# Top-two expert mixture combined with a gated recurrent layer and MLP

A Trainium2 kernel in raw Bass, and a series of changes to it. Each change is traced through the code, then its result is given.

The kernel runs in blocks. `normalise_and_route` normalises rows, assigns each to two experts and splits the expert weights into high and low parts; `experts` runs `T` tiles of 128 gathered rows through two products; `prepare_weights` splits the remaining weights; `recurrent_and_mix` runs a software pipeline over row blocks. In `experts`, GpSimd gathers rows, PE transposes and multiplies, ScalarE makes high parts and the ReLU, VectorE makes low parts, squares and copies, and SP stores. PSUM and SBUF slots alternate by `n % 2` or by `RING`, and counting semaphores order the hand-overs between engines within a block. In `recurrent_and_mix` each engine executes `period(p, par)` in its own order, with a loop for the middle blocks and straight code at both ends. Waits are absolute counts, so each producer must make exactly the number of increments that its consumers assume.

## The inputs

The reference program's inputs, by name, type and shape:

~~~text
L0_attn_x: float32 [8, 1024, 256]
L0_attn_gamma1: float32 [256]
L0_attn_W_in: float32 [768, 256]
L0_attn_conv_w: float32 [384, 1, 4]
L0_attn_conv_b: float32 [384]
L0_attn_W_gates: float32 [768, 384]
L0_attn_b_gates: float32 [768]
L0_attn_forget_base: float32 [384]
L0_attn_W_out: float32 [256, 384]
L0_attn_gamma2: float32 [256]
L0_attn_W_grow: float32 [1024, 256]
L0_attn_W_shrink: float32 [256, 512]
L0_ffn_router_w: float32 [8, 256]
L0_ffn_w1: float32 [8, 256, 512]
L0_ffn_w2: float32 [8, 512, 256]
~~~

## The kernel

This version passes the check below. Parts that the changes do not touch are left out, as marked.

~~~python
from contextlib import ExitStack
import concourse.bass as bass
from concourse import mybir
P = 128
F32 = mybir.dt.float32
F32R = mybir.dt.float32r
BF16 = mybir.dt.bfloat16
U32 = mybir.dt.uint32
I32 = mybir.dt.int32
ALU = mybir.AluOpType
ACT = mybir.ActivationFunctionType
AX_X = mybir.AxisListType.X
ds = bass.ds
LN_EPS = 1e-5
BETA_EPS = 1e-6
ALPHA_LOG_SCALE = -8.0
BIG = 3.0e38
GROUP = 4
class Chain:
    def __init__(self, eng, sem):
        self.eng, self.sem, self.n, self.base = eng, sem, 0, None
    def link(self, ins):
        ins.then_inc(self.sem, 1)
        self.n += 1
        self.eng.wait_ge(self.sem, self.n if self.base is None else self.base + self.n)
    def repeat(self, i, first, per_turn):
        self.base = (i - first) * per_turn
        self.mark = self.n
# ... lines 29 to 32 left out
def normalise_and_route(nc, sb, t, x, router_w, w1, w2, xn_dram):
    N, D = x.shape
    E, _, H = w1.shape
    NT = N // P
    NG = NT // GROUP
    KD, KH = D // P, H // P
    GC = GROUP * P
    T = t["tiles"]
    WD = KD * H
# ... lines 42 to 45 left out
    with ExitStack() as ctx:
        def sem(name):
            return ctx.enter_context(nc.semaphore(name))
        def tile(name, shape, dt=F32):
            return ctx.enter_context(nc.sbuf_tensor(name, shape, dt))
# ... lines 51 to 115 left out
        xT_ps = ctx.enter_context(nc.psum_tensor("xT_ps", [P, 2, KD, GC], F32))
        lg_ps = ctx.enter_context(nc.psum_tensor("lg_ps", [P, 2, GC], F32))
        pf_ps = ctx.enter_context(nc.psum_tensor("pf_ps", [P, 2, NT * E], F32))
        ident = t["ident"]
        block = ctx.enter_context(nc.Block())
        TURNS = NG // 2
        @block.sync
        def _(sp):
            def group_of(view, g):
                return view[g] if isinstance(g, int) else view[ds(g, 1)].rearrange("o p q d -> (o p) q d")
            def expert_in(i):
                for src, dst, landed in ((w1_v, stage1, w1_in), (w2_v, stage2, w2_in)):
# ... lines 128 to 130 left out
                    sp.dma_start(dst[:].rearrange("p (k n) -> p k n", k=s.shape[1]), s).then_inc(landed, 16)
            def turn(i, last):
                for j in range(2):
                    g = 2 * i + j
# ... lines 135 to 148 left out
            for j in range(2):
                sp.wait_ge(xn_stored[j], 16 * TURNS)
        @block.gpsimd
        def _(pool):
            pool.iota(row_f[:], pattern=[[1, P]], base=0, channel_multiplier=0, allow_small_or_imprecise_dtypes=True)
            pool.iota(col_f[:], pattern=[[0, 1]], base=0, channel_multiplier=1, allow_small_or_imprecise_dtypes=True)
            pool.iota(iota_e[:], pattern=[[1, E]], base=-E, channel_multiplier=0, allow_small_or_imprecise_dtypes=True)
            pool.iota(iota_cap[:], pattern=[[P, NT]], base=0, channel_multiplier=0, allow_small_or_imprecise_dtypes=True)
            pool.iota(iota_a[:], pattern=[[1, T]], base=0, channel_multiplier=0, allow_small_or_imprecise_dtypes=True)
            pool.iota(iota_ab[:], pattern=[[1, T]], base=0, channel_multiplier=0, allow_small_or_imprecise_dtypes=True)
            pool.iota(iota_b[:], pattern=[[1, P]], base=0, channel_multiplier=0, allow_small_or_imprecise_dtypes=True)
            pool.iota(iota_t[:], pattern=[[1, NT]], base=0, channel_multiplier=0, allow_small_or_imprecise_dtypes=True)
            pool.memset(ones[:], 1.0)
            pool.memset(zeros_nt[:], 0.0)
            pool.memset(eps[:], LN_EPS).then_inc(pool_const, 1)
            def split_low(i, first):
                for n, (stage, landed) in enumerate(((stage1, w1_in), (stage2, w2_in))):
                    pool.wait_ge(w_hi, 2 * i + n + 1)
                    at = ds(i * 2 * WD + n * WD, WD)
                    pool.tensor_tensor(t["w_lo"][:, at], stage[:], t["w_hi"][:, at].bitcast(F32),
                                       ALU.subtract).then_inc(w_lo, 1)
            with pool.Fori(0, E) as i:
                split_low(i, False)
        @block.scalar
        def _(act):
            def deviations(g, j, first):
# ... lines 175 to 178 left out
                act.activation(sv[:, j], mv[:, j, :, 1], ACT.Sqrt).then_inc(std_ready, 1)
            def turn(i, first, last):
                for j in range(2):
                    g = 2 * i + j
# ... lines 183 to 191 left out
                    act.wait_ge(landed, 16 * (i + 1))
                    act.activation(t["w_hi"][:, ds(i * 2 * WD + j * WD, WD)], stage[:], ACT.Copy).then_inc(w_hi, 1)
            act.wait_ge(pool_const, 1)
            deviations(0, 0, True)
# ... lines 196 to 202 left out
        def _(pe):
            pe.wait_ge(small_in, 16)
            pe.wait_ge(dve_const, 1)
            for k in range(KD):
                tr = pe.transpose(pf_ps[:, 0, k * E:(k + 1) * E], rrow[:, k * P:(k + 1) * P], ident[0:E, 0:E])
            tr.then_inc(rT_psum, 1)
            def transposes(g, j, first):
                pe.wait_ge(xn_ready, g + 1)
                if not first:
                    pe.wait_ge(xT_ready, g - 1)
                for k in range(KD):
                    for q in range(GROUP):
                        tr = pe.transpose(xT_ps[:, j, k, q * P:(q + 1) * P], xn[:, j, q, k * P:(k + 1) * P], ident[:])
                tr.then_inc(xT_psum, 1)
            def logits(g, j, copied):
                pe.wait_ge(xT_ready, g + 1)
# ... lines 219 to 256 left out
        def _(dve):
            ch = Chain(dve, dve_chain)
            dve.wait_ge(pool_const, 1)
            dve.tensor_scalar(ident[:], row_f[:], col_f[:], None, ALU.is_equal).then_inc(dve_const, 1)
            dve.tensor_scalar(tri[:], row_f[:], col_f[:], None, ALU.is_gt)
            def stats(g, i, j):
# ... lines 263 to 327 left out
            dve.tensor_tensor(chosen[:], oh[0][:], oh[1][:], ALU.add).then_inc(chosen_ready, 1)
            dve.tensor_tensor(ix[:], best[1][:], best[0][:], ALU.subtract).then_inc(score_gap, 1)
            dve.wait_ge(prefix_psum, 1)
            ch.link(dve.tensor_copy(tot[:], pf_ps[:, 1].rearrange("p (t e) -> p e t", e=E)))
# ... lines 332 to 382 left out
def experts(nc, t, xn_dram, y_dram, raw_loads):
    T = t["tiles"]
    D = xn_dram.shape[1]
    KD = D // P
    H = t["H"]
    KH = H // P
    WD = KD * H
    E = t["E"]
    RING = 4
    with ExitStack() as ctx:
        def sem(name):
            return ctx.enter_context(nc.semaphore(name))
        def tile(name, shape, dt=F32):
            return ctx.enter_context(nc.sbuf_tensor(name, shape, dt))
        idx = [tile(f"idx{n}", [P, 1], U32) for n in range(RING)]
# ... lines 398 to 407 left out
        x_ps = ctx.enter_context(nc.psum_tensor("x_ps", [P, 2, 512], F32))
        h_ps = ctx.enter_context(nc.psum_tensor("h_ps", [P, 2, 512], F32))
        hT_ps = ctx.enter_context(nc.psum_tensor("hT_ps", [P, 2, 512], F32))
        y_ps = ctx.enter_context(nc.psum_tensor("y_ps", [P, 2, 512], F32))
# ... lines 412 to 420 left out
        TURNS = T // RING
        assert T % RING == 0
        @block.gpsimd
        def _(pool):
            def pick(a, n, i):
                if not (isinstance(i, int) and i == 0):
                    pool.wait_ge(gathered[n], 16 * i)
                pool.tensor_copy(idx[n][:], t["token_of_slot"][:, ds(a, 1)]).then_inc(idx_ready, 1)
            def gather(a, n, i):
                if not (isinstance(i, int) and i == 0):
                    pool.wait_ge(x_turned, a - RING + 1)
                pool.wait_ge(idx_ready, a + 1)
                pool.tensor_tensor(spare[:, n:n + 1], minus_half[:], minus_half[:], ALU.add)
                pool.indirect_dma_start(xg[n][:], None, xn_dram,
                                        bass.IndirectOffsetOnAxis(ap=idx[n][:], axis=0)).then_inc(gathered[n], 16)
            pool.memset(minus_half[:], -0.5)
            pick(0, 0, 0)
            for n in range(RING):
                pick(n + 1, (n + 1) % RING, (n + 1) // RING)
                gather(n, n, 0)
            with pool.Fori(1, TURNS - 1) as i:
                for n in range(RING):
                    pick(RING * i + n + 1, (n + 1) % RING, i + (n + 1) // RING)
                    gather(RING * i + n, n, i)
            for n in range(RING):
                if n + 1 < RING:
                    pick(T - RING + n + 1, n + 1, TURNS - 1)
                gather(T - RING + n, n, TURNS - 1)
        @block.tensor
        def _(pe):
            def turn_x(a, n, i):
                pe.wait_ge(gathered[n % RING], 16 * (i + n // RING + 1))
                if not (isinstance(a, int) and a < 2):
                    pe.wait_ge(x_lo_ready, a - 1)
                for k in range(KD):
                    tr = pe.transpose(x_ps[:, n % 2, k * P:(k + 1) * P], xg[n % RING][:, k * P:(k + 1) * P], ident[:])
                tr.then_inc(x_turned, 1)
            def weights_of(a):
                return pe.value_load(t["tile_expert"][0:1, ds(a, 1)], min_val=0, max_val=(E - 1) * 2 * WD)
            def first_product(a, n, start):
                pe.wait_ge(x_lo_ready, a + 1)
                if not (isinstance(a, int) and a < 2):
                    pe.wait_ge(h2_ready, a - 1)
                for k in range(KD):
                    at = ds(start + k * H, H)
                    xs = slice(k * P, (k + 1) * P)
                    out = h_ps[:, n % 2, 0:H]
                    pe.matmul(out, x_hi[:, n % 2, xs], w_hi[:, at], start=(k == 0), stop=False)
                    pe.matmul(out, x_hi[:, n % 2, xs], w_lo[:, at], start=False, stop=False)
                    mm = pe.matmul(out, x_lo[:, n % 2, xs], w_hi[:, at], start=False, stop=(k == KD - 1))
                mm.then_inc(h_done, 1)
            def turn_h(a, n):
                pe.wait_ge(h2_ready, a + 1)
                if not (isinstance(a, int) and a < 2):
                    pe.wait_ge(h_lo_ready, a - 1)
                for k in range(KH):
                    tr = pe.transpose(hT_ps[:, n % 2, k * P:(k + 1) * P], h2[:, n % 2, k * P:(k + 1) * P], ident[:])
                tr.then_inc(h_turned, 1)
            def second_product(a, n, start):
                pe.wait_ge(h_lo_ready, a + 1)
                if not (isinstance(a, int) and a < 2):
                    pe.wait_ge(y_copied, a - 1)
                for k in range(KH):
                    at = ds(start + WD + k * D, D)
                    hs = slice(k * P, (k + 1) * P)
                    out = y_ps[:, n % 2, 0:D]
                    pe.matmul(out, h_hi[:, n % 2, hs], w_hi[:, at], start=(k == 0), stop=False)
                    pe.matmul(out, h_hi[:, n % 2, hs], w_lo[:, at], start=False, stop=False)
                    mm = pe.matmul(out, h_lo[:, n % 2, hs], w_hi[:, at], start=False, stop=(k == KH - 1))
                mm.then_inc(y_done, 1)
            def step(a, n, i):
                last = isinstance(a, int) and a + 1 >= T
                this = weights_of(a)
                after = None if last else weights_of(a + 1)
                if not (isinstance(a, int) and a + 2 >= T):
                    turn_x(a + 2, n + 2, i)
                turn_h(a, n)
                if not last:
                    first_product(a + 1, n + 1, after)
                second_product(a, n, this)
            turn_x(0, 0, 0)
            turn_x(1, 1, 0)
            first_product(0, 0, weights_of(0))
            for n in range(RING):
                step(n, n, 0)
            with pe.Fori(1, TURNS - 1) as i:
                for n in range(RING):
                    step(RING * i + n, n, i)
            for n in range(RING):
                step(T - RING + n, n, TURNS - 1)
        @block.scalar
        def _(act):
            def high_x(a, n):
                act.wait_ge(x_turned, a + 1)
                if not (isinstance(a, int) and a < 2):
                    act.wait_ge(h_done, a - 1)
                act.activation(x_hi[:, n % 2], x_ps[:, n % 2, 0:D], ACT.Copy).then_inc(x_hi_ready, 1)
            def relu_h(a, n):
                act.wait_ge(h_done, a + 1)
                if not (isinstance(a, int) and a < 2):
                    act.wait_ge(h2_ready, a - 1)
                act.activation(relu[:, n % 2], h_ps[:, n % 2, 0:H], ACT.Relu).then_inc(relu_ready, 1)
            def high_h(a, n):
                act.wait_ge(h_turned, a + 1)
                if not (isinstance(a, int) and a < 2):
                    act.wait_ge(y_done, a - 1)
                act.activation(h_hi[:, n % 2], hT_ps[:, n % 2, 0:H], ACT.Copy).then_inc(h_hi_ready, 1)
            def step(a, n):
                if not (isinstance(a, int) and a + 2 >= T):
                    high_x(a + 2, n + 2)
                high_h(a, n)
                if not (isinstance(a, int) and a + 1 >= T):
                    relu_h(a + 1, n + 1)
# ... lines 534 to 544 left out
        def _(dve):
            def low_x(a, n):
                dve.wait_ge(x_hi_ready, a + 1)
                if not (isinstance(a, int) and a < 2):
                    dve.wait_ge(h_done, a - 1)
                dve.tensor_tensor(x_lo[:, n % 2], x_ps[:, n % 2, 0:D], x_hi[:, n % 2].bitcast(F32),
                                  ALU.subtract).then_inc(x_lo_ready, 1)
            def square(a, n):
                dve.wait_ge(relu_ready, a + 1)
                if not (isinstance(a, int) and a < 2):
                    dve.wait_ge(h_turned, a - 1)
                dve.tensor_tensor(h2[:, n % 2], h_ps[:, n % 2, 0:H], relu[:, n % 2], ALU.mult).then_inc(h2_ready, 1)
            def low_h(a, n):
                dve.wait_ge(h_hi_ready, a + 1)
                if not (isinstance(a, int) and a < 2):
                    dve.wait_ge(y_done, a - 1)
                dve.tensor_tensor(h_lo[:, n % 2], hT_ps[:, n % 2, 0:H], h_hi[:, n % 2].bitcast(F32),
                                  ALU.subtract).then_inc(h_lo_ready, 1)
            def copy_y(a, n, i):
                dve.wait_ge(y_done, a + 1)
                if not (isinstance(i, int) and i == 0):
                    dve.wait_ge(y_stored[n], 16 * i)
                dve.tensor_copy(y_sb[:, n], y_ps[:, n % 2, 0:D]).then_inc(y_copied, 1)
            def step(a, n, i):
                if not (isinstance(a, int) and a + 2 >= T):
                    low_x(a + 2, n + 2)
                low_h(a, n)
                if not (isinstance(a, int) and a + 1 >= T):
                    square(a + 1, n + 1)
                copy_y(a, n, i)
# ... lines 575 to 585 left out
        def _(sp):
            for dst, src in raw_loads:
                sp.dma_start(dst, src).then_inc(raw_in, 16)
            def store(a, n):
                sp.wait_ge(y_copied, a + 1)
                sp.dma_start(y_dram[ds(a * P, P), :], y_sb[:, n]).then_inc(y_stored[n], 16)
            for n in range(RING):
                store(n, n)
            with sp.Fori(1, TURNS) as i:
                for n in range(RING):
                    store(RING * i + n, n)
            for n in range(RING):
                sp.wait_ge(y_stored[n], 16 * TURNS)
            sp.wait_ge(raw_in, 16 * len(raw_loads))
def weight_plan(D, HID, GHID):
# ... lines 601 to 606 left out
def prepare_weights(nc, t):
    plan, total = t["plan"], t["plan_columns"]
    raw, w_hi, w_lo, ident = t["raw"], t["wa_hi"], t["wa_lo"], t["ident"]
    BANKS, PER = 4, 512 // P
# ... lines 611 to 618 left out
    with ExitStack() as ctx:
        w_ps = ctx.enter_context(nc.psum_tensor("w_ps", [P, BANKS, 512], F32))
        turned = ctx.enter_context(nc.semaphore("w_turned"))
        hi_done = ctx.enter_context(nc.semaphore("w_hi_done"))
        lo_done = ctx.enter_context(nc.semaphore("w_lo_done"))
        rate = ctx.enter_context(nc.semaphore("rate"))
        absf = ctx.enter_context(nc.sbuf_tensor("absf", [P, 3], F32))
        ex = ctx.enter_context(nc.sbuf_tensor("ex", [P, 3], F32))
        z = ctx.enter_context(nc.sbuf_tensor("z", [P, 3], F32))
        z2 = ctx.enter_context(nc.sbuf_tensor("z2", [P, 3], F32))
        poly = ctx.enter_context(nc.sbuf_tensor("poly", [P, 3], F32))
        chain = ctx.enter_context(nc.semaphore("dve_chain_2b"))
        block = ctx.enter_context(nc.Block())
        @block.tensor
        def _(pe):
            for n in range(batches):
                if n >= BANKS:
                    pe.wait_ge(lo_done, n - BANKS + 1)
                for q in range(PER):
                    at = blocks[n * PER + q]
                    tr = pe.transpose(w_ps[:, n % BANKS, q * P:(q + 1) * P], raw[:, at:at + P], ident[:])
                tr.then_inc(turned, 1)
        @block.scalar
        def _(act):
            act.activation(absf[:], t["forget_base"][:], ACT.Abs).then_inc(rate, 1)
            act.wait_ge(rate, 1)
            act.activation(ex[:], absf[:], ACT.Exp, scale=-1.0).then_inc(rate, 1)
            for n in range(batches):
                act.wait_ge(turned, n + 1)
                act.activation(w_hi[:, n * 512:(n + 1) * 512], w_ps[:, n % BANKS], ACT.Copy).then_inc(hi_done, 1)
        @block.vector
        def _(dve):
            ch = Chain(dve, chain)
            dve.wait_ge(rate, 2)
            ch.link(dve.tensor_scalar(z[:], ex[:], 2.0, None, ALU.add))
            ch.link(dve.reciprocal(z2[:], z[:]))
            ch.link(dve.tensor_tensor(z[:], ex[:], z2[:], ALU.mult))
            ch.link(dve.tensor_tensor(z2[:], z[:], z[:], ALU.mult))
            ch.link(dve.tensor_scalar(poly[:], z2[:], 1.0 / 17, 1.0 / 15, ALU.mult, ALU.add))
            for odd in (13, 11, 9, 7, 5, 3, 1):
                ch.link(dve.tensor_tensor(poly[:], poly[:], z2[:], ALU.mult))
                ch.link(dve.tensor_scalar(poly[:], poly[:], 1.0 / odd, None, ALU.add))
            ch.link(dve.tensor_tensor(poly[:], poly[:], z[:], ALU.mult))
            ch.link(dve.tensor_scalar(z[:], t["forget_base"][:], 0.0, None, ALU.max))
            ch.link(dve.scalar_tensor_tensor(poly[:], poly[:], 2.0, z[:], ALU.mult, ALU.add))
            ch.link(dve.tensor_scalar(t["log_rate"][:], poly[:], ALPHA_LOG_SCALE, None, ALU.mult))
            for n in range(batches):
                dve.wait_ge(hi_done, n + 1)
                at = slice(n * 512, (n + 1) * 512)
                dve.tensor_tensor(w_lo[:, at], w_ps[:, n % BANKS], w_hi[:, at].bitcast(F32),
                                  ALU.subtract).then_inc(lo_done, 1)
            dve.wait_ge(lo_done, batches)
def recurrent_and_mix(nc, t, x, xn_dram, y_dram, out, blocks_per_batch):
    N, D = x.shape
    B = GROUP * P
    NB = N // B
    plan = t["plan"]
    KD = D // P
    KV = plan["gates"][2]
    KG = plan["shrink"][2]
    HALO = 3
# ... lines 680 to 686 left out
    def real(b):
        return not isinstance(b, int) or 0 <= b < NB
    with ExitStack() as ctx:
        def sem(name):
            return ctx.enter_context(nc.semaphore(name))
        def tile(name, shape, dt=F32):
            return ctx.enter_context(nc.sbuf_tensor(name, shape, dt))
# ... lines 694 to 726 left out
        A_ps = ctx.enter_context(nc.psum_tensor("A_ps", [P, 4, 512], F32))
        T_ps = ctx.enter_context(nc.psum_tensor("T_ps", [P, KD, 512], F32))
        O_ps = ctx.enter_context(nc.psum_tensor("O_ps", [P, 2, 512], F32))
# ... lines 730 to 750 left out
        block = ctx.enter_context(nc.Block())
        def run(eng, period, chain=None):
            for p in range(4):
                period(p, p % 2)
            n0 = chain.n if chain else 0
            period(4, 0)
            period(5, 1)
            per_turn = chain.n - n0 if chain else 0
            with eng.Fori(3, NB // 2 - 1) as i:
                if chain:
                    chain.repeat(i, 3, per_turn)
                period(2 * i, 0)
                period(2 * i + 1, 1)
            if chain:
                chain.end_turn(NB // 2 - 4, per_turn)
            for p in range(NB - 2, NB + 3):
                period(p, p % 2)
        @block.sync
        def _(sp):
            def load_xn(b):
                if real(b):
                    room(sp, xr_ready, b)
                    sp.dma_start(xn_t[:], rows(xn_dram, b)).then_inc(xn_in, 16)
            def period(p, par):
                if real(p - 3):
                    room(sp, out_done, p - 3)
                    sp.dma_start(x_t[:], rows(x, p - 3)).then_inc(x_in, 16)
                load_xn(p + 1)
                if real(p - 1):
                    room(sp, out_mult, p - 2)
                    sp.dma_start(x2[:, 1 - par], rows(xn_dram, p - 1)).then_inc(x2_in[1 - par], 16)
                if real(p - 3):
                    sp.wait_ge(out_done, p - 2)
                    sp.dma_start(rows(out, p - 3), mix[:]).then_inc(out_stored, 16)
            load_xn(0)
            run(sp, period)
            sp.wait_ge(out_stored, 16 * NB)
        @block.tensor
        def _(pe):
            def product(out, lhs_hi, lhs_lo, rhs_hi, rhs_lo, first, last):
                pe.matmul(out, lhs_hi, rhs_hi, start=first, stop=False)
                pe.matmul(out, lhs_hi, rhs_lo, start=False, stop=False)
# ... lines 793 to 807 left out
            def turn(src, done):
                for k in range(KD):
                    for q in range(GROUP):
                        tr = pe.transpose(T_ps[:, k, q * P:(q + 1) * P], src[:, q, k * P:(k + 1) * P], ident[:])
                tr.then_inc(done, 1)
            def turn_x(b):
                if real(b):
                    pe.wait_ge(xr_ready, b + 1)
                    room(pe, x2_lo_ready, b - 2)
                    room(pe, x_lo_ready, b)
                    turn(scaled, x_turned)
            def s1(b, ns):
                if not real(b):
                    return
                for n in ns:
                    if n == 0:
                        pe.wait_ge(x_lo_ready, b + 1)
                    if n < 4:
                        room(pe, sig_done, 2 * KV * (b - 1) + 3 + n)
                    else:
                        pe.wait_ge(v_copied, KV * b + n - 3)
                    channels("in", (n + KV) % (2 * KV), n % 4, xT_hi, xT_lo).then_inc(in_done, 1)
            def s2(b, ms):
                if not real(b):
                    return
                for m in ms:
                    if m == 0:
                        pe.wait_ge(v_lo_ready, KV * (b + 1))
                        pe.wait_ge(gate_done, KV * (b + 1))
                    if m < 4:
                        if real(b - 2):
                            pe.wait_ge((gelu2_done, gv_ready)[m % 2], KG * (b - 2) + 3 + m // 2)
                    else:
                        pe.wait_ge(sig_done, 2 * KV * b + m - 3)
                    channels("gates", m, (m + 2) % 4, v_hi, v_lo).then_inc(g_done, 1)
            def s3(b):
# ... lines 844 to 846 left out
                for q in range(GROUP):
# ... lines 848 to 850 left out
                    if q % 2:
                        mm.then_inc(hawk_done, 1)
            def s4(b):
                if real(b):
                    pe.wait_ge(x2r_ready, b + 1)
                    pe.wait_ge(x_lo_ready, min(b + 3, NB) if isinstance(b, int) else b + 3)
                    turn(scaled, x2_turned)
            def s5(b):
# ... lines 859 to 861 left out
                for n in range(2 * KG):
                    c, half = n // 2, n % 2
                    if n >= 4:
                        pe.wait_ge((gelu2_done, gv_ready)[half], KG * b + c - 1)
                    elif not real(b + 2):
                        if n == 0:
# ... lines 868 to 872 left out
                    else:
                        pe.wait_ge(gate_done, KV * (b + 2) + n)
                    channels("grow", c + half * KG, (n + 2) % 4, x2T_hi, x2T_lo).then_inc(grow_done, 1)
            def s6(b):
                if not real(b):
                    return
                pe.wait_ge(gv_lo_ready, KG * (b + 1))
                for q in range(GROUP):
                    if q % 2 == 0:
                        pe.wait_ge(hawk_added, min(2 * b + q // 2 + 3, 2 * NB) if isinstance(b, int) else 2 * b + q // 2 + 3)
                    mm = tokens("shrink", q, gv_hi, gv_lo)
                    if q % 2:
                        mm.then_inc(mlp_done, 1)
            def period(p, par):
                s1(p, range(0, KV))
                s4(p - 2)
                s1(p, range(KV, 2 * KV))
                s5(p - 2)
                s2(p, range(0, 4))
                turn_x(p + 1)
                s2(p, range(4, 2 * KV))
                s3(p - 1)
                s6(p - 2)
            turn_x(0)
            run(pe, period)
        @block.scalar
        def _(act):
            def high_x(b):
                if real(b):
                    act.wait_ge(x_turned, b + 1)
                    room(act, in_done, 2 * KV * b)
                    for k in range(KD):
                        ins = act.activation(xT_hi[:, k], T_ps[:, k], ACT.Copy, scale=t["gamma1"][:, k:k + 1])
                    ins.then_inc(x_hi_ready, 1)
            def copy_v(b):
                for c in range(KV):
                    act.wait_ge(in_done, 2 * KV * b + c + 1)
                    room(act, conv_done, KV * (b - 1) + c + 1)
                    act.activation(vraw[:, c, HALO:], A_ps[:, c % 4], ACT.Copy).then_inc(v_copied, 1)
            def gelu_gate(b, par):
                for c in range(KV):
                    act.wait_ge(in_done, 2 * KV * b + KV + c + 1)
                    room(act, gh_ready, KV * (b - 2) + c + 1)
                    act.activation(gate[:, par, c], A_ps[:, (KV + c) % 4], ACT.Gelu).then_inc(gate_done, 1)
            def high_v(b, c):
                if real(b):
                    act.wait_ge(conv_done, KV * b + c + 1)
                    room(act, g_done, 2 * KV * b)
                    act.activation(v_hi[:, c], vc[:, c], ACT.Copy).then_inc(v_hi_ready, 1)
            def high_x2(b):
                act.wait_ge(x2_turned, b + 1)
# ... lines 924 to 932 left out
            def high_gv(b, c):
                if real(b):
                    act.wait_ge(gv_ready, KG * b + c + 1)
                    room(act, mlp_done, 2 * b)
                    act.activation(gv_hi[:, c], gv[:, c % 2], ACT.Copy).then_inc(gv_hi_ready, 1)
            def gates(b, ms):
                if not real(b):
                    return
                for m in ms:
                    act.wait_ge(g_done, 2 * KV * b + m + 1)
                    dst = sigf[:, m] if m < KV else inj[:, m - KV]
                    if m < KV:
                        room(act, alpha_ready, KV * b)
                    else:
                        room(act, scan_done, KV * (b - 1) + m - KV + 1)
                    act.activation(dst, A_ps[:, (m + 2) % 4], ACT.Sigmoid,
                                   bias=t["b_gates"][:, m:m + 1]).then_inc(sig_done, 1)
            def high_gh(b):
                if real(b):
                    for c in range(KV):
                        act.wait_ge(gh_ready, KV * b + c + 1)
                        room(act, hawk_done, 2 * b)
                        act.activation(gh_hi[:, c], beta_h[:, c], ACT.Copy).then_inc(gh_hi_ready, 1)
            def decay(b):
                for c in range(KV):
# ... lines 958 to 965 left out
            def period(p, par):
                def squares(b, bpar):
                    if real(b):
                        act.wait_ge(hawk_added, 2 * b + 2)
                        act.wait_ge(x_turned, min(b + 3, NB) if isinstance(b, int) else b + 3)
                        for q in range(GROUP):
                            ins = act.activation(scaled[:, q], x2[:, bpar, q], ACT.Square, accum_out=n2[:, q:q + 1])
                        ins.then_inc(n2_ready, 1)
                b = p - 2
                if real(p):
                    copy_v(p)
                if real(b):
                    high_x2(b)
                if real(p):
                    gelu_gate(p, par)
                high_v(p, 0)
                gelu(b, 0)
                high_v(p, 1)
                gelu(b, 1)
                high_gv(b, 0)
                high_v(p, 2)
                gelu(b, 2)
                high_gv(b, 1)
                gelu(b, 3)
                high_gv(b, 2)
                high_gv(b, 3)
                gates(p, range(0, KV))
                high_x(p + 1)
                high_gh(p - 1)
                gates(p, range(KV, 2 * KV))
                if real(b):
                    act.wait_ge(moe_ready, b + 1)
                    room(act, out_stored, 16 * b)
                    act.activation(mix[:], ya[:], ACT.Sigmoid).then_inc(sg_ready, 1)
                if real(p):
                    decay(p)
                squares(p - 1, 1 - par)
                if real(p):
                    for c in range(KV):
                        act.wait_ge(om_ready, KV * p + c + 1)
                        act.activation(beta_h[:, c], beta_h[:, c], ACT.Sqrt, bias=beta_eps[:]).then_inc(beta_ready, 1)
            act.wait_ge(const_ready, 1)
            high_x(0)
            run(act, period)
        @block.vector
        def _(dve):
            ch = Chain(dve, dve_chain)
            dve.memset(beta_eps[:], BETA_EPS)
            dve.memset(minus_half[:], -0.5)
            ch.link(dve.memset(vraw[:, :, 0:HALO], 0.0))
            dve.memset(hlast[:], 0.0).then_inc(const_ready, 1)
            def scale_x(b):
                if real(b):
                    dve.wait_ge(xn_in, 16 * (b + 1))
                    room(dve, x2_turned, b - 2)
                    room(dve, x_turned, b)
                    for q in range(GROUP):
                        ins = dve.tensor_scalar(scaled[:, q], xn_t[:, q], t["r1"][:, ds(GROUP * b + q, 1)],
                                                None, ALU.mult)
                    ins.then_inc(xr_ready, 1)
            def low(b, gamma, hi, lo, hi_ready, lo_ready, used, value):
# ... lines 1027 to 1031 left out
                ins.then_inc(lo_ready, 1)
            def low_x(b):
                if real(b):
                    low(b, t["gamma1"], xT_hi, xT_lo, x_hi_ready, x_lo_ready, in_done, 2 * KV * b)
            def convolve(b, par, c):
                if real(b):
                    dve.wait_ge(v_copied, KV * b + c + 1)
                    room(dve, xg1_ready, KV * (b - 1) + c + 1)
                    room(dve, v_lo_ready, KV * (b - 1) + c + 1)
                    ch.link(dve.tensor_scalar(vc[:, c], vraw[:, c, 0:B], t["conv_w"][:, c, 0:1], t["conv_b"][:, c:c + 1],
                                              ALU.mult, ALU.add))
                    for k in range(1, HALO + 1):
                        ch.link(dve.scalar_tensor_tensor(vc[:, c], vraw[:, c, k:k + B], t["conv_w"][:, c, k:k + 1],
                                                         vc[:, c], ALU.mult, ALU.add))
                    if par == 0:
                        ins = dve.tensor_copy(vraw[:, c, 0:HALO], vraw[:, c, B:B + HALO])
                    else:
                        ins = dve.memset(vraw[:, c, 0:HALO], 0.0)
                    ins.then_inc(conv_done, 1)
            def mixture(b):
                for n in range(2):
                    dve.wait_ge(y_in[n], 16 * GROUP * (b + 1))
                for q in range(GROUP):
                    ins = dve.tensor_scalar(ya[:, q], ya[:, q], t["wts"][:, 0, ds(GROUP * b + q, 1)], None, ALU.mult)
                ch.link(ins)
                for q in range(GROUP):
                    ins = dve.scalar_tensor_tensor(ya[:, q], yb[:, q], t["wts"][:, 1, ds(GROUP * b + q, 1)], ya[:, q],
                                                   ALU.mult, ALU.add)
                ins.then_inc(moe_ready, 1)
            def low_v(b, c):
                if real(b):
                    dve.wait_ge(v_hi_ready, KV * b + c + 1)
                    room(dve, g_done, 2 * KV * b)
                    dve.tensor_tensor(v_lo[:, c], vc[:, c], v_hi[:, c].bitcast(F32),
                                      ALU.subtract).then_inc(v_lo_ready, 1)
            def add_mlp(b, par):
                for n in range(2):
                    dve.wait_ge(mlp_done, 2 * b + n + 1)
                    xs = x2[:, par, 2 * n:2 * n + 2].rearrange("p q d -> p (q d)")
                    dve.tensor_tensor(xs, O_ps[:, n], xs, ALU.add).then_inc(mlp_added, 1)
            def add_hawk(b, par):
                dve.wait_ge(x2_in[par], 16 * (b // 2 + 1) if isinstance(b, int) else (b - par) * 8 + 16)
                for n in range(2):
                    dve.wait_ge(hawk_done, 2 * b + n + 1)
                    xs = x2[:, par, 2 * n:2 * n + 2].rearrange("p q d -> p (q d)")
                    dve.tensor_tensor(xs, O_ps[:, n], xs, ALU.add).then_inc(hawk_added, 1)
            def recur(b, par):
                for c in range(KV):
                    dve.wait_ge(xg_ready, KV * b + c + 1)
# ... lines 1081 to 1085 left out
                for c in range(KV):
                    dve.wait_ge(scan_done, KV * b + c + 1)
                    dve.wait_ge(gate_done, KV * b + c + 1)
                    dve.tensor_tensor(beta_h[:, c], gate[:, par, c], beta_h[:, c], ALU.mult).then_inc(gh_ready, 1)
            def low_gh(b):
                for c in range(KV):
                    dve.wait_ge(gh_hi_ready, KV * b + c + 1)
                    room(dve, hawk_done, 2 * b)
                    dve.tensor_tensor(gh_lo[:, c], beta_h[:, c], gh_hi[:, c].bitcast(F32),
                                      ALU.subtract).then_inc(gh_lo_ready, 1)
            def multiply(b, c):
                if real(b):
# ... lines 1098 to 1102 left out
            def low_gv(b, c):
                if real(b):
                    dve.wait_ge(gv_hi_ready, KG * b + c + 1)
                    room(dve, mlp_done, 2 * b)
                    dve.tensor_tensor(gv_lo[:, c], gv[:, c % 2], gv_hi[:, c].bitcast(F32),
                                      ALU.subtract).then_inc(gv_lo_ready, 1)
            def period(p, par):
                b = p - 2
                convolve(p, par, 0)
                if real(b):
                    low(b, t["gamma2"], x2T_hi, x2T_lo, x2_hi_ready, x2_lo_ready, grow_done, 2 * KG * b)
                convolve(p, par, 1)
                low_v(p, 0)
                convolve(p, par, 2)
                multiply(b, 0)
                low_v(p, 1)
                multiply(b, 1)
                low_gv(b, 0)
                low_v(p, 2)
                multiply(b, 2)
                low_gv(b, 1)
                multiply(b, 3)
                low_gv(b, 2)
                low_gv(b, 3)
                scale_x(p + 1)
                if real(p - 1):
                    recur(p - 1, 1 - par)
                low_x(p + 1)
                if real(p - 1):
                    low_gh(p - 1)
                if real(b):
                    mixture(b)
                if real(p - 1):
                    add_hawk(p - 1, 1 - par)
                if real(p):
                    for c in range(KV):
                        dve.wait_ge(a2_ready, KV * p + c + 1)
                        dve.tensor_scalar(beta_h[:, c], beta_h[:, c], -1.0, 1.0, ALU.mult, ALU.add).then_inc(om_ready, 1)
                if real(p - 1):
                    dve.wait_ge(r2_ready, p)
                    for q in range(GROUP):
                        ins = dve.tensor_scalar(scaled[:, q], x2[:, 1 - par, q], r2[:, q:q + 1], float(D) ** 0.5,
                                                ALU.mult, ALU.mult)
                    ins.then_inc(x2r_ready, 1)
                if real(b):
                    add_mlp(b, par)
            scale_x(0)
            low_x(0)
            run(dve, period, ch)
        @block.gpsimd
        def _(pool):
            def period(p, par):
                b = p - 1
                if real(b):
                    for c in range(KV):
# ... lines 1158 to 1160 left out
                if real(p - 3):
                    e = p - 3
                    pool.wait_ge(gated, e + 1)
                    pool.wait_ge(mlp_added, 2 * e + 2)
                    pool.tensor_tensor(mix[:], mix[:], x2[:, 1 - par], ALU.mult).then_inc(out_mult, 1)
                    pool.wait_ge(out_mult, e + 1)
                    pool.wait_ge(x_in, 16 * (e + 1))
# ... lines 1168 to 1175 left out
                if real(b):
# ... lines 1177 to 1180 left out
                    for n in range(2):
                        room(pool, y_in[n], 16 * GROUP * b)
                    pool.tensor_copy(yidx[:], t["slots"][:, :, ds(GROUP * b, GROUP)]).then_inc(yidx_ready, 1)
                    pool.wait_ge(yidx_ready, b + 1)
                    pool.tensor_tensor(spare[:], minus_half[0:1, 0:1], minus_half[0:1, 0:1], ALU.add)
# ... lines 1186 to 1192 left out
def build(nc, x, gamma1, W_in, conv_w, conv_b, W_gates, b_gates, forget_base, W_out, gamma2, W_grow, W_shrink,
          router_w, w1, w2, out, xn_dram, y_dram):
    batches, S, D = x.shape
    N = batches * S
    E, _, H = w1.shape
    HID, GHID = W_out.shape[1], W_shrink.shape[1]
    T = 2 * N // P + E
    T = -(-T // 4) * 4
    xf = x.rearrange("b s d -> (b s) d")
    of = out.rearrange("b s d -> (b s) d")
    plan, columns = weight_plan(D, HID, GHID)
    with ExitStack() as ctx:
        def keep(name, shape, dt=F32):
            return ctx.enter_context(nc.sbuf_tensor(name, shape, dt))
# ... lines 1207 to 1220 left out
        t["raw_in"] = ctx.enter_context(nc.semaphore("raw_in"))
        ctx.enter_context(nc.allow_non_contiguous_dma(reason="small vectors, one element a partition"))
        with ExitStack() as moe:
            WE = E * 2 * (D // P) * H
            t["w_hi"] = moe.enter_context(nc.sbuf_tensor("w_hi", [P, WE], F32R))
            t["w_lo"] = moe.enter_context(nc.sbuf_tensor("w_lo", [P, WE], F32R))
            normalise_and_route(nc, None, t, xf, router_w, w1, w2, xn_dram)
            t["raw"] = moe.enter_context(nc.sbuf_tensor("raw", [P, columns], F32))
# ... lines 1229 to 1242 left out
INPUTS = ["L0_attn_x", "L0_attn_gamma1", "L0_attn_W_in", "L0_attn_conv_w", "L0_attn_conv_b", "L0_attn_W_gates",
          "L0_attn_b_gates", "L0_attn_forget_base", "L0_attn_W_out", "L0_attn_gamma2", "L0_attn_W_grow",
          "L0_attn_W_shrink", "L0_ffn_router_w", "L0_ffn_w1", "L0_ffn_w2"]
def kernel(**inputs):
# ... lines 1247 to 1251 left out
    for name in INPUTS:
        a = np.ascontiguousarray(inputs[name])
        arrays[f"in_{name}"] = a
        args.append(nc.dram_tensor(f"in_{name}", a.shape, mybir.dt.from_np(a.dtype), kind="ExternalInput").ap())
    b, s, d = inputs["L0_attn_x"].shape
    e = inputs["L0_ffn_w1"].shape[0]
    tiles = -(-(2 * b * s // P + e) // 4) * 4
    out = nc.dram_tensor("out_0", (b, s, d), F32, kind="ExternalOutput").ap()
    xn_dram = nc.dram_tensor("xn_rows", (b * s, d), F32, kind="Internal").ap()
    y_dram = nc.dram_tensor("y_rows", (tiles * P, d), F32, kind="Internal").ap()
    build(nc, *args, out, xn_dram, y_dram)
    r = run_bass_kernel_spmd(nc, [arrays], core_ids=[0])
    return r.results[0]["out_0"]
~~~

## The check

Each version is built for the chip and then run in the instruction-level simulator with its race detector on. The run must end, and the outputs must be finite and agree with the reference within bounds. A version can fail by a data race (a PSUM bank conflict among them), a semaphore race, a deadlock, NaN or inf, wrong values, a read of memory that it has not written, or a refusal by the build. The simulator fills memory that was never written with NaN and refuses most reads of bytes that still belong to an earlier tile.

## Change 1, to the kernel above

This one passes the check and is taken as given; some later changes start from it.

~~~diff
--- before.py
+++ after.py
@@ -16,6 +16,7 @@
 ALPHA_LOG_SCALE = -8.0
 BIG = 3.0e38
 GROUP = 4
+RING = 8
 class Chain:
     def __init__(self, eng, sem):
         self.eng, self.sem, self.n, self.base = eng, sem, 0, None
@@ -388,7 +389,6 @@
     KH = H // P
     WD = KD * H
     E = t["E"]
-    RING = 4
     with ExitStack() as ctx:
         def sem(name):
             return ctx.enter_context(nc.semaphore(name))
@@ -455,8 +455,12 @@
                 for k in range(KD):
                     tr = pe.transpose(x_ps[:, n % 2, k * P:(k + 1) * P], xg[n % RING][:, k * P:(k + 1) * P], ident[:])
                 tr.then_inc(x_turned, 1)
-            def weights_of(a):
-                return pe.value_load(t["tile_expert"][0:1, ds(a, 1)], min_val=0, max_val=(E - 1) * 2 * WD)
+            def weights_of(a, count):
+                _, starts = nc.values_load_multi_w_load_instructions(
+                    t["tile_expert"][0:1, ds(a, count)], engines=[mybir.EngineType.PE],
+                    min_val=0, max_val=(E - 1) * 2 * WD,
+                    skip_runtime_bounds_check_because="block 1 caps the expert at E - 1")
+                return starts
             def first_product(a, n, start):
                 pe.wait_ge(x_lo_ready, a + 1)
                 if not (isinstance(a, int) and a < 2):
@@ -471,16 +475,18 @@
                 mm.then_inc(h_done, 1)
             def turn_h(a, n):
                 pe.wait_ge(h2_ready, a + 1)
-                if not (isinstance(a, int) and a < 2):
-                    pe.wait_ge(h_lo_ready, a - 1)
+                if not (isinstance(a, int) and a < 1):
+                    pe.wait_ge(h_lo_ready, 2 * a)
                 for k in range(KH):
-                    tr = pe.transpose(hT_ps[:, n % 2, k * P:(k + 1) * P], h2[:, n % 2, k * P:(k + 1) * P], ident[:])
+                    part, at = k // (KH // 2), k % (KH // 2) * P
+                    tr = pe.transpose(hT_ps[:, part, at:at + P], h2[:, n % 2, k * P:(k + 1) * P], ident[:])
                 tr.then_inc(h_turned, 1)
             def second_product(a, n, start):
-                pe.wait_ge(h_lo_ready, a + 1)
                 if not (isinstance(a, int) and a < 2):
                     pe.wait_ge(y_copied, a - 1)
                 for k in range(KH):
+                    if k % (KH // 2) == 0:
+                        pe.wait_ge(h_lo_ready, 2 * a + k // (KH // 2) + 1)
                     at = ds(start + WD + k * D, D)
                     hs = slice(k * P, (k + 1) * P)
                     out = y_ps[:, n % 2, 0:D]
@@ -488,26 +494,27 @@
                     pe.matmul(out, h_hi[:, n % 2, hs], w_lo[:, at], start=False, stop=False)
                     mm = pe.matmul(out, h_lo[:, n % 2, hs], w_hi[:, at], start=False, stop=(k == KH - 1))
                 mm.then_inc(y_done, 1)
-            def step(a, n, i):
+            def step(a, n, i, starts):
                 last = isinstance(a, int) and a + 1 >= T
-                this = weights_of(a)
-                after = None if last else weights_of(a + 1)
                 if not (isinstance(a, int) and a + 2 >= T):
                     turn_x(a + 2, n + 2, i)
                 turn_h(a, n)
                 if not last:
-                    first_product(a + 1, n + 1, after)
-                second_product(a, n, this)
+                    first_product(a + 1, n + 1, starts[n + 1])
+                second_product(a, n, starts[n])
             turn_x(0, 0, 0)
             turn_x(1, 1, 0)
-            first_product(0, 0, weights_of(0))
+            starts = weights_of(0, RING + 1)
+            first_product(0, 0, starts[0])
             for n in range(RING):
-                step(n, n, 0)
+                step(n, n, 0, starts)
             with pe.Fori(1, TURNS - 1) as i:
+                starts = weights_of(RING * i, RING + 1)
                 for n in range(RING):
-                    step(RING * i + n, n, i)
+                    step(RING * i + n, n, i, starts)
+            starts = weights_of(T - RING, RING)
             for n in range(RING):
-                step(T - RING + n, n, TURNS - 1)
+                step(T - RING + n, n, TURNS - 1, starts)
         @block.scalar
         def _(act):
             def high_x(a, n):
@@ -524,7 +531,8 @@
                 act.wait_ge(h_turned, a + 1)
                 if not (isinstance(a, int) and a < 2):
                     act.wait_ge(y_done, a - 1)
-                act.activation(h_hi[:, n % 2], hT_ps[:, n % 2, 0:H], ACT.Copy).then_inc(h_hi_ready, 1)
+                for part, half in enumerate((slice(0, H // 2), slice(H // 2, H))):
+                    act.activation(h_hi[:, n % 2, half], hT_ps[:, part, 0:H // 2], ACT.Copy).then_inc(h_hi_ready, 1)
             def step(a, n):
                 if not (isinstance(a, int) and a + 2 >= T):
                     high_x(a + 2, n + 2)
@@ -555,11 +563,12 @@
                     dve.wait_ge(h_turned, a - 1)
                 dve.tensor_tensor(h2[:, n % 2], h_ps[:, n % 2, 0:H], relu[:, n % 2], ALU.mult).then_inc(h2_ready, 1)
             def low_h(a, n):
-                dve.wait_ge(h_hi_ready, a + 1)
                 if not (isinstance(a, int) and a < 2):
                     dve.wait_ge(y_done, a - 1)
-                dve.tensor_tensor(h_lo[:, n % 2], hT_ps[:, n % 2, 0:H], h_hi[:, n % 2].bitcast(F32),
-                                  ALU.subtract).then_inc(h_lo_ready, 1)
+                for part, half in enumerate((slice(0, H // 2), slice(H // 2, H))):
+                    dve.wait_ge(h_hi_ready, 2 * a + part + 1)
+                    dve.tensor_tensor(h_lo[:, n % 2, half], hT_ps[:, part, 0:H // 2], h_hi[:, n % 2, half].bitcast(F32),
+                                      ALU.subtract).then_inc(h_lo_ready, 1)
             def copy_y(a, n, i):
                 dve.wait_ge(y_done, a + 1)
                 if not (isinstance(i, int) and i == 0):
~~~

## Change 2, on top of change 1

~~~diff
--- before.py
+++ after.py
@@ -16,7 +16,6 @@
 ALPHA_LOG_SCALE = -8.0
 BIG = 3.0e38
 GROUP = 4
-RING = 8
 class Chain:
     def __init__(self, eng, sem):
         self.eng, self.sem, self.n, self.base = eng, sem, 0, None
@@ -389,6 +388,7 @@
     KH = H // P
     WD = KD * H
     E = t["E"]
+    RING = 4
     with ExitStack() as ctx:
         def sem(name):
             return ctx.enter_context(nc.semaphore(name))
@@ -475,18 +475,16 @@
                 mm.then_inc(h_done, 1)
             def turn_h(a, n):
                 pe.wait_ge(h2_ready, a + 1)
-                if not (isinstance(a, int) and a < 1):
-                    pe.wait_ge(h_lo_ready, 2 * a)
+                if not (isinstance(a, int) and a < 2):
+                    pe.wait_ge(h_lo_ready, a - 1)
                 for k in range(KH):
-                    part, at = k // (KH // 2), k % (KH // 2) * P
-                    tr = pe.transpose(hT_ps[:, part, at:at + P], h2[:, n % 2, k * P:(k + 1) * P], ident[:])
+                    tr = pe.transpose(hT_ps[:, n % 2, k * P:(k + 1) * P], h2[:, n % 2, k * P:(k + 1) * P], ident[:])
                 tr.then_inc(h_turned, 1)
             def second_product(a, n, start):
+                pe.wait_ge(h_lo_ready, a + 1)
                 if not (isinstance(a, int) and a < 2):
                     pe.wait_ge(y_copied, a - 1)
                 for k in range(KH):
-                    if k % (KH // 2) == 0:
-                        pe.wait_ge(h_lo_ready, 2 * a + k // (KH // 2) + 1)
                     at = ds(start + WD + k * D, D)
                     hs = slice(k * P, (k + 1) * P)
                     out = y_ps[:, n % 2, 0:D]
@@ -531,8 +529,7 @@
                 act.wait_ge(h_turned, a + 1)
                 if not (isinstance(a, int) and a < 2):
                     act.wait_ge(y_done, a - 1)
-                for part, half in enumerate((slice(0, H // 2), slice(H // 2, H))):
-                    act.activation(h_hi[:, n % 2, half], hT_ps[:, part, 0:H // 2], ACT.Copy).then_inc(h_hi_ready, 1)
+                act.activation(h_hi[:, n % 2], hT_ps[:, n % 2, 0:H], ACT.Copy).then_inc(h_hi_ready, 1)
             def step(a, n):
                 if not (isinstance(a, int) and a + 2 >= T):
                     high_x(a + 2, n + 2)
@@ -563,12 +560,11 @@
                     dve.wait_ge(h_turned, a - 1)
                 dve.tensor_tensor(h2[:, n % 2], h_ps[:, n % 2, 0:H], relu[:, n % 2], ALU.mult).then_inc(h2_ready, 1)
             def low_h(a, n):
+                dve.wait_ge(h_hi_ready, a + 1)
                 if not (isinstance(a, int) and a < 2):
                     dve.wait_ge(y_done, a - 1)
-                for part, half in enumerate((slice(0, H // 2), slice(H // 2, H))):
-                    dve.wait_ge(h_hi_ready, 2 * a + part + 1)
-                    dve.tensor_tensor(h_lo[:, n % 2, half], hT_ps[:, part, 0:H // 2], h_hi[:, n % 2, half].bitcast(F32),
-                                      ALU.subtract).then_inc(h_lo_ready, 1)
+                dve.tensor_tensor(h_lo[:, n % 2], hT_ps[:, n % 2, 0:H], h_hi[:, n % 2].bitcast(F32),
+                                  ALU.subtract).then_inc(h_lo_ready, 1)
             def copy_y(a, n, i):
                 dve.wait_ge(y_done, a + 1)
                 if not (isinstance(i, int) and i == 0):
~~~

The change returns `RING` to a local 4 and `turn_h`, `high_h`, `low_h` and `second_product` to whole-tile form, keeping the batched `weights_of`. Two things are to be checked: whether `starts` holds the right offset for every `starts[n]` and `starts[n + 1]` that `step` uses, and whether all waits on `h_hi_ready` and `h_lo_ready` match one increment per tile.

`build` rounds `T` up to a multiple of 4, so `TURNS` turns of the local `RING = 4` cover it. `weights_of(0, RING + 1)` loads tiles 0 to 4; `step` takes `starts[n]` for tile `n` and at most `starts[4]` for the tile after it. In the loop the base is `RING * i`, so the same indices name tiles `a` and `a + 1`, and the highest column read is 4 * (`TURNS` - 2) + 4 = `T` - 4. The last turn loads four offsets; at `n` = 3 `last` is true, so `starts[4]` is never taken. Every offset belongs to its tile.

`high_h` makes one activation and one `h_hi_ready` increment per tile. `low_h` waits for `a + 1`, so ScalarE has left the bank before VectorE reads it. `low_h` makes one `h_lo_ready` increment, and `second_product` waits for `a + 1`, the whole tile. `turn_h` refills bank `n % 2` after `a - 1`, which is `low_h` of tile `a - 2`, the bank's last reader. With `RING` even, `n % 2` equals the parity of `a`, so waits and banks agree.

Verdict: it passes the check.

Result: the version passed the check.

## Change 3, on top of change 1

~~~diff
--- before.py
+++ after.py
@@ -893,16 +893,17 @@
                     if q % 2:
                         mm.then_inc(mlp_done, 1)
             def period(p, par):
-                s1(p, range(0, KV))
-                s4(p - 2)
                 s1(p, range(KV, 2 * KV))
                 s5(p - 2)
                 s2(p, range(0, 4))
                 turn_x(p + 1)
                 s2(p, range(4, 2 * KV))
                 s3(p - 1)
+                s1(p + 1, range(0, KV))
                 s6(p - 2)
+                s4(p - 1)
             turn_x(0)
+            s1(0, range(0, KV))
             run(pe, period)
         @block.scalar
         def _(act):
@@ -914,7 +915,7 @@
                         ins = act.activation(xT_hi[:, k], T_ps[:, k], ACT.Copy, scale=t["gamma1"][:, k:k + 1])
                     ins.then_inc(x_hi_ready, 1)
             def copy_v(b):
-                for c in range(KV):
+                for c in range(KV if real(b) else 0):
                     act.wait_ge(in_done, 2 * KV * b + c + 1)
                     room(act, conv_done, KV * (b - 1) + c + 1)
                     act.activation(vraw[:, c, HALO:], A_ps[:, c % 4], ACT.Copy).then_inc(v_copied, 1)
@@ -981,8 +982,6 @@
                             ins = act.activation(scaled[:, q], x2[:, bpar, q], ACT.Square, accum_out=n2[:, q:q + 1])
                         ins.then_inc(n2_ready, 1)
                 b = p - 2
-                if real(p):
-                    copy_v(p)
                 if real(b):
                     high_x2(b)
                 if real(p):
@@ -999,8 +998,8 @@
                 high_gv(b, 2)
                 high_gv(b, 3)
                 gates(p, range(0, KV))
+                high_gh(p - 1)
                 high_x(p + 1)
-                high_gh(p - 1)
                 gates(p, range(KV, 2 * KV))
                 if real(b):
                     act.wait_ge(moe_ready, b + 1)
@@ -1008,6 +1007,7 @@
                     act.activation(mix[:], ya[:], ACT.Sigmoid).then_inc(sg_ready, 1)
                 if real(p):
                     decay(p)
+                copy_v(p + 1)
                 squares(p - 1, 1 - par)
                 if real(p):
                     for c in range(KV):
@@ -1015,6 +1015,7 @@
                         act.activation(beta_h[:, c], beta_h[:, c], ACT.Sqrt, bias=beta_eps[:]).then_inc(beta_ready, 1)
             act.wait_ge(const_ready, 1)
             high_x(0)
+            copy_v(0)
             run(act, period)
         @block.vector
         def _(dve):
@@ -1117,10 +1118,11 @@
                                       ALU.subtract).then_inc(gv_lo_ready, 1)
             def period(p, par):
                 b = p - 2
-                convolve(p, par, 0)
+                convolve(p, par, 1)
                 if real(b):
                     low(b, t["gamma2"], x2T_hi, x2T_lo, x2_hi_ready, x2_lo_ready, grow_done, 2 * KG * b)
-                convolve(p, par, 1)
+                if real(p - 3):
+                    add_mlp(p - 3, 1 - par)
                 low_v(p, 0)
                 convolve(p, par, 2)
                 multiply(b, 0)
@@ -1136,17 +1138,17 @@
                 scale_x(p + 1)
                 if real(p - 1):
                     recur(p - 1, 1 - par)
+                    low_gh(p - 1)
+                if real(b):
+                    mixture(b)
                 low_x(p + 1)
-                if real(p - 1):
-                    low_gh(p - 1)
-                if real(b):
-                    mixture(b)
                 if real(p - 1):
                     add_hawk(p - 1, 1 - par)
                 if real(p):
                     for c in range(KV):
                         dve.wait_ge(a2_ready, KV * p + c + 1)
                         dve.tensor_scalar(beta_h[:, c], beta_h[:, c], -1.0, 1.0, ALU.mult, ALU.add).then_inc(om_ready, 1)
+                convolve(p + 1, 1 - par, 0)
                 if real(p - 1):
                     dve.wait_ge(r2_ready, p)
                     for q in range(GROUP):
~~~

The change moves the first half of `s1`, `copy_v` and channel 0 of `convolve` one period ahead, moves `s4` to the period's end, reorders neighbouring steps, and calls `add_mlp(p - 3, 1 - par)` early in the period. Two things are to be checked: whether `convolve` runs once for channel 0 of every block, and whether `add_mlp` runs once for every block.

After the change VectorE's `period` calls `convolve(p, par, 1)`, `convolve(p, par, 2)` and `convolve(p + 1, 1 - par, 0)`. Its prologue is `scale_x(0)`, `low_x(0)` and `run(dve, period, ch)`, and `run` starts at `p` = 0. Channel 0 is therefore convolved for blocks 1 onwards and never for block 0.

In period 0, `convolve(0, 0, 1)` waits for `v_copied` at 2, which `copy_v(0)` in ScalarE's prologue supplies, fills `vc[:, 1]` and raises `conv_done` to 1. On ScalarE, `high_v(0, 0)` waits for `conv_done` at `KV * b + c + 1` = 1. Channel 1's increment satisfies that, and the activation copies `vc[:, 0]`, which no `convolve` has filled. `low_v(p, 0)` waits for `v_hi_ready`, so ScalarE makes this unwritten read first.

The second place also fails. The early `add_mlp(p - 3, 1 - par)` joins `add_mlp(b, par)`, which still ends the period, so block 0 is added in period 2 and again in period 3. Period 0 comes before both.

Verdict: it reads memory that it has not written, or goes out of bounds.

Result: the version read memory that it had not written, or went out of bounds.

~~~text
RuntimeError: Attempt to read data for sbuf tensor vc (id: 115) accessed memory that's potentially conflicting with
  - w_lo (line 1237, 
~~~

## Change 4, to the kernel above

~~~diff
--- before.py
+++ after.py
@@ -524,7 +524,8 @@
                 act.wait_ge(h_turned, a + 1)
                 if not (isinstance(a, int) and a < 2):
                     act.wait_ge(y_done, a - 1)
-                act.activation(h_hi[:, n % 2], hT_ps[:, n % 2, 0:H], ACT.Copy).then_inc(h_hi_ready, 1)
+                for half in (slice(0, H // 2), slice(H // 2, H)):
+                    act.activation(h_hi[:, n % 2, half], hT_ps[:, n % 2, half], ACT.Copy).then_inc(h_hi_ready, 1)
             def step(a, n):
                 if not (isinstance(a, int) and a + 2 >= T):
                     high_x(a + 2, n + 2)
~~~

The change splits `high_h`'s copy into two activations over the halves of `hT_ps[:, n % 2]`, each incrementing `h_hi_ready`. Two things are to be checked: whether `low_h`'s wait for `h_hi_ready` at `a + 1` implies both halves of tile `a`'s `h_hi` are written, and whether `turn_h`'s wait on `h_lo_ready` implies both activations have finished reading the bank it refills.

For tile 0, `turn_h` fills bank 0 of `hT_ps`. `high_h(0, 0)` then issues two activations with no wait between them, reading columns `0:H // 2` and `H // 2:H` of that one bank. The first completes and `h_hi_ready` becomes 1. `low_h(0, 0)` waits for `a + 1` = 1, so VectorE starts and reads `hT_ps[:, n % 2, 0:H]` while the second activation may read the same bank; nothing orders them. The Trainium skill, "PSUM — Partial Sum Buffer", counts two engines' reads of one bank and quadrant as a collision that corrupts data.

The same pair carries a second fault: the subtraction also reads the half of `h_hi` that the second activation writes. Both faults come from the same unordered pair of instructions.

At the second place, `h_lo_ready` at `a - 1` does not cover both activations, since `low_h` of that tile asked for too few increments. `turn_h` also waits for `h2_ready` at `a + 1`, so for `relu_h` of tile `a`, which ScalarE queues behind `high_h` of tile `a - 1`. The collision is in tile 0, before any refill.

Verdict: it fails with a data race.

Result: the version failed with a data race.

~~~text
PsumBankConflict: PSUM bank conflict (core 0): DVE READ(hT_ps) and the earlier Activation READ(hT_ps) both use PSUM bank 4, partitions 0-31, and nothing orders them: the earlier instruction is Activation instruction #87 and engine DVE is only synchronized with Activation instructions through #86. Two engines may not access one 2048-byte PSUM bank within the same 32-partition quadrant at the same time, reads included and whether or not their bytes overlap (here partitions 0-127 on Activation and 0-127 on DVE): the bank is one single-ported RAM per partition and the hardware does not arbitrate. On trn2 the NEFF runs to completion and NRT reports TRAINIUM_NC_ERROR_TYPE_PSUM_COLLISION (NRT_EXEC_COMPLETED_WITH_ERR, code 1004), a colliding read can return corrupted data and a colliding Activation or DVE write is mostly dropped; measured for every pairing of a PE write, an Activation read or write and a DVE read or write in one block, clean across quadrants and across banks. Order the two with a semaphore wait, or put them on different banks. (neuron-cc's scheduler fences such pairs, in a pass concourse does not run; Tile serializes the accesses to each PSUM bank.)
[cut]
~~~
